# A change to a kernel

A Trainium2 kernel in Tile. Each change is traced through the code before it is run; then its result is given, and at the end why.

## The kernel

This version passes the check below.

~~~python
from contextlib import ExitStack
import concourse.bass as bass
import concourse.tile as tile
from concourse import mybir
from concourse.bass import ds, ts
from concourse.masks import make_identity, make_upper_triangular
from concourse._compat import with_exitstack
F32 = mybir.dt.float32
F32R = mybir.dt.float32r
F16 = mybir.dt.float16
I32 = mybir.dt.int32
U32 = mybir.dt.uint32
AF = mybir.ActivationFunctionType
ALU = mybir.AluOpType
AX = mybir.AxisListType
PSUM = bass.MemoryType.PSUM
DRAM = bass.MemoryType.DRAM
P = 128
B, L, C = 4, 512, 512
CC = C // P
CX = 256
D = 128
E, K, F = 64, 4, 128
NT = B * L // P
TB = L // P
NSH, H = 2, 512
HC = NSH * H // P
HG = 2
HT = 256
ND = 4
GU = CC * 2 * F
R2 = 25
NT1 = E + R2
NOV = B * L * K // P - 1
NJ = NT1 + NOV
NOV1 = 8
S_SCORES = 5.0
S_RANKS = 2.0
S_PLACES = 5.0
S_TABLE = 12.0
S_FIRST = 7.0
S_NEXT = 2.6
S_LAST = 40.0
NA = 1
LN_EPS = 1e-5
@with_exitstack
def flamingo_kernel(
    ctx: ExitStack,
    tc: tile.TileContext,
    x, ctxT, g_xattn, g_ffn, WqT, bq, WkT, bk,
    WrT, router_bias, affT, te_W1T, te_b1, te_W2T, te_b2,
    Wexp,
    out,
):
    nc = tc.nc
    xf = x.rearrange("b t c -> (b t) c")
    of = out.rearrange("b t c -> (b t) c")
    const = ctx.enter_context(tc.tile_pool(name="const", bufs=1))
    keep = ctx.enter_context(tc.tile_pool(name="keep", bufs=1))
    small = ctx.enter_context(tc.tile_pool(name="small", bufs=3))
    dram = ctx.enter_context(tc.tile_pool(name="dram", bufs=1, space=DRAM))
    xn2_dram = dram.tile([B * L + P, C + K], F32, name="xn2_dram")
    accs = [dram.tile([B * L + P, C], F32, name=f"acc{i}") for i in range(NA)]
    ps = ctx.enter_context(tc.tile_pool(name="ps", bufs=1, space=PSUM))
    def bank(tag="mm"):
        return ps.tile([P, 512], F32, tag=tag, name=tag, bufs=3)
    def mm3(o, a, b, start, stop):
        nc.tensor.matmul(o, lhsT=a[0], rhs=b[1], start=start, stop=False)
        nc.tensor.matmul(o, lhsT=a[0], rhs=b[0], start=False, stop=False)
        nc.tensor.matmul(o, lhsT=a[1], rhs=b[0], start=False, stop=stop)
    def split(dst, src, sub=None):
        nc.scalar.copy(dst[0], src)
        (sub or nc.vector).tensor_sub(dst[1], src, dst[0].bitcast(F32))
    spare = ctx.enter_context(tc.tile_pool(name="spare", bufs=1))
    route = ctx.enter_context(ExitStack())
    rpool = route.enter_context(tc.tile_pool(name="route", bufs=1, side="right"))
    apair = ctx.enter_context(tc.tile_pool(name="apair", bufs=2))
    wraw = ctx.enter_context(tc.tile_pool(name="wraw", bufs=2))
    attn = ctx.enter_context(ExitStack())
    acon = attn.enter_context(tc.tile_pool(name="acon", bufs=1))
    early = ctx.enter_context(ExitStack())
    hpool = early.enter_context(tc.tile_pool(name="early", bufs=1, side="right"))
    apool = attn.enter_context(tc.tile_pool(name="attn", bufs=1))
    xs = [keep.tile([P, TB, C], F32, tag=f"x{b}", name=f"x_{b}") for b in range(B)]
    ctx_t = []
    def load_x(b):
        for t in range(TB):
            nc.sync.dma_start(xs[b][:, t, :], xf[ts(b * TB + t, P), :])
    def load_ctx(b):
        c_t = hpool.tile([P, 2, L], F32, tag="ctx", name=f"ctx_{b}")
        if b:
            nc.sync.dma_start(c_t, ctxT[b].rearrange("(c p) n -> p c n", p=P))
        else:
            for c in range(2):
                nc.sync.dma_start(c_t[:, c, :], ctxT[b, ts(c, P), :])
        ctx_t.append(c_t)
    wqk = hpool.tile([P, 2, 2, D], F32, tag="A", name="wqk", bufs=4)
    nc.sync.dma_start(wqk[:, 0], WqT.rearrange("(c p) d -> p c d", p=P))
    nc.sync.dma_start(wqk[:, 1], WkT.rearrange("(c p) d -> p c d", p=P))
    load_ctx(0)
    load_x(0)
    bqk = hpool.tile([P, 2], F32, name="bqk")
    nc.sync.dma_start(bqk[:, 0:1], bq.rearrange("(d o) -> d o", o=1))
    nc.sync.dma_start(bqk[:, 1:2], bk.rearrange("(d o) -> d o", o=1))
    gates = const.tile([P, 2], F32, name="gates")
    nc.sync.dma_start(gates[:, 0:1], g_xattn.rearrange("(o d) -> o d", o=1).broadcast_to([P, 1]))
    nc.sync.dma_start(gates[:, 1:2], g_ffn.rearrange("(o d) -> o d", o=1).broadcast_to([P, 1]))
    load_ctx(1)
    load_x(1)
    load_x(2)
    load_x(3)
    ident = const.tile([P, P], F32, name="ident")
    make_identity(nc, ident)
    ones = const.tile([P, P], F32, name="ones")
    nc.gpsimd.memset(ones, 1.0)
    onesh = const.tile([P, P], F16, name="onesh")
    nc.gpsimd.memset(onesh, 1.0)
    tri = const.tile([P, P], F32, name="tri")
    make_upper_triangular(nc, tri, diag=False)
    before = const.tile([P, P], F16, name="before")
    nc.gpsimd.tensor_copy(before, tri)
    identh = const.tile([P, P], F16, name="identh")
    nc.gpsimd.tensor_copy(identh, ident)
    twice = const.tile([E, 2, E], F16, name="twice")
    for i in range(2):
        nc.gpsimd.tensor_copy(twice[:, i], ident[:E, :E])
    eps = const.tile([P, 1], F32, name="eps")
    nc.gpsimd.memset(eps, LN_EPS)
    first = const.tile([P, 1], F32, name="first")
    nc.scalar.activation(first, ones[:, 0:1], AF.Sqrt)
    def iota(name, shape, pattern, cm, dt=F32, base=0):
        i = const.tile(shape, I32, name=name + "_i")
        nc.gpsimd.iota(i, pattern=pattern, base=base, channel_multiplier=cm)
        f = const.tile(shape, dt, name=name)
        nc.gpsimd.tensor_copy(f, i)
        return f
    row = iota("row", [P, NJ], [[1, NJ]], 0, F16)
    part = iota("part", [P, 1], [[1, 1]], 1)
    tok = iota("tok", [P, NT], [[P, NT]], 1, base=1)
    void = iota("void", [P, 1], [[1, 1]], 1, base=B * L + 1)
    fulls = iota("fulls", [P, NT - 1], [[P, NT - 1]], 0, base=P)
    gap = iota("gap", [P, E], [[-1, E]], 0, base=E - 1)
    gapc = iota("gapc", [P, 1], [[1, 1]], -1, base=E - 1)
    wr_f = acon.tile([P, CC, E], F32, name="wr_f")
    nc.sync.dma_start(wr_f, WrT.rearrange("(c p) e -> p c e", p=P))
    rb = rpool.tile([P, E], F32, name="rb")
    nc.sync.dma_start(rb, router_bias.rearrange("(o e) -> o e", o=1).broadcast_to([P, E]))
    aff = rpool.tile([ND, E], F32, name="aff")
    nc.sync.dma_start(aff, affT)
    w1 = acon.tile([P, CC, HT], F32, name="w1")
    nc.sync.dma_start(w1, te_W1T.rearrange("(c p) f -> p c f", p=P))
    b1 = rpool.tile([P, HT // P], F32, name="b1")
    nc.sync.dma_start(b1, te_b1.rearrange("(c p) -> p c", p=P), allow_slow_non_contiguous=True)
    w2 = rpool.tile([P, HT // P, ND], F32, name="w2")
    nc.sync.dma_start(w2, te_W2T.rearrange("(c p) d -> p c d", p=P))
    b2 = rpool.tile([1, ND], F32, name="b2")
    nc.sync.dma_start(b2, te_b2.rearrange("(o d) -> o d", o=1))
    wqk2 = [hpool.tile([P, 2, 2, D], F32R, name=f"wqk{i}") for i in "hl"]
    split(wqk2, wqk)
    wr = [acon.tile([P, CC, 2, E], F32R, name=f"wr{i}") for i in "hl"]
    def split_router():
        for i in range(2):
            split([w[:, :, i, :] for w in wr], wr_f)
    def transposed(src, dst):
        pt = ps.tile([P, CC * P], F32, tag="tr", name="tr", bufs=2)
        for c in range(CC):
            nc.tensor.transpose(pt[:, ts(c, P)], src[:, ts(c, P)], ident)
        split(dst, pt.rearrange("p (c t) -> p c t", c=CC))
    mv1 = acon.tile([P, NT, 2], F32, name="mv1")
    r1 = acon.tile([P, NT], F32, name="r1")
    nm1 = acon.tile([P, NT], F32, name="nm1")
    def stats(b):
        for t in range(TB):
            st = small.tile([P, 6], F32, tag="bnst", name="bnst")
            nc.vector.bn_stats(st, xs[b][:, t, :])
            nc.vector.bn_aggr(mv1[:, b * TB + t, :], st)
    def rsqrt(out, v, scale, n):
        w, h, q = (
            small.tile([P, n], d, tag=f"rs{i}{n}", name=f"rs{i}", bufs=1) for i, d in enumerate([F32, I32, F32])
        )
        nc.vector.tensor_scalar(w, v, scale, LN_EPS, ALU.mult, ALU.add)
        nc.vector.tensor_single_scalar(h, w.bitcast(I32), 1, op=ALU.arith_shift_right)
        nc.vector.tensor_scalar(h, h, -1.0, float(0x5F3759DF), ALU.mult, ALU.add)
        y = h.bitcast(F32)
        for i in range(3):
            nc.vector.tensor_mul(q, y, y)
            nc.vector.scalar_tensor_tensor(q, q, -0.5, w, ALU.mult, ALU.mult)
            nc.vector.scalar_tensor_tensor(out, q, 1.5, y, ALU.add, ALU.mult)
            y = out
    def rstd(lo, hi):
        if lo:
            rsqrt(r1[:, lo:hi], mv1[:, lo:hi, 1], 1.0, hi - lo)
        else:
            nc.scalar.activation(r1[:, lo:hi], mv1[:, lo:hi, 1], AF.Sqrt, bias=eps)
            nc.vector.reciprocal(r1[:, lo:hi], r1[:, lo:hi])
        nc.vector.scalar_tensor_tensor(
            nm1[:, lo:hi], mv1[:, lo:hi, 0], -1.0, r1[:, lo:hi], ALU.mult, ALU.mult
        )
    xT = [[keep.tile([P, CC, L], F32R, tag=f"xT{b}{i}", name=f"xT_{b}{i}") for i in "hl"] for b in range(B)]
    xmT = rpool.tile([P, CC, B], F32, name="xmT")
    tg = const.tile([P, 2], F32, name="tg")
    ATs = {}
    def heads(b):
        cs = [v[:, 0:2, :] for v in xT[b]]
        if b:
            split(cs, ctx_t[b], nc.gpsimd)
        else:
            for c in range(2):
                split([v[:, c, :] for v in cs], ctx_t[b][:, c, :])
        qk = []
        for i in range(2):
            pq = bank()
            for c in range(2):
                mm3(pq, [w[:, i, c, :] for w in wqk2], [v[:, c, :] for v in cs], c == 0, c == 1)
            d = [hpool.tile([P, L], F32R, tag=f"qk{i}{j}", name=f"qk{i}{j}") for j in "hl"]
            nc.scalar.activation(d[0], pq, AF.Identity, bias=bqk[:, i : i + 1])
            nc.vector.scalar_tensor_tensor(
                d[1], pq, bqk[:, i : i + 1], d[0].bitcast(F32), ALU.add, ALU.subtract
            )
            qk.append(d)
        if 0 < b < B - 1:
            load_ctx(b + 1)
        return qk
    def normed(b):
        for t in range(TB):
            xn = hpool.tile([P, C], F32, tag="xn", name="xn", bufs=3)
            i = b * TB + t
            if b:
                nc.scalar.activation(
                    xn, xs[b][:, t, :], AF.Identity, bias=nm1[:, i : i + 1], scale=r1[:, i : i + 1]
                )
            else:
                nc.vector.tensor_scalar(
                    xn, xs[b][:, t, :], mv1[:, i, 0:1], r1[:, i : i + 1], ALU.subtract, ALU.mult
                )
            transposed(xn, [v[:, :, ts(t, P)] for v in xT[b]])
    def softmax(b, qk):
        ATs[b] = [apair.tile([P, CC, C], F32R, tag=f"AT{i}", name=f"AT{i}") for i in "hl"]
        As = []
        for m in range(CC):
            pe = bank()
            mm3(pe, [v[:, ts(m, P)] for v in qk[0]], qk[1], True, True)
            nmax = small.tile([P, 1], F32, tag="nmax", name="nmax")
            nc.vector.tensor_reduce(nmax, pe, AX.X, ALU.max, negate=True)
            A = hpool.tile([P, C], F32, tag="A", name="A", bufs=4)
            z = small.tile([P, 1], F32, tag="z", name="z")
            nc.scalar.activation(A, pe, AF.Exp, bias=nmax, accum_out=z)
            rz = small.tile([P, 1], F32, tag="rz", name="rz")
            nc.vector.reciprocal(rz, z)
            nc.vector.tensor_mul(rz, rz, tg[:, 0:1])
            if b or m % 2:
                nc.gpsimd.tensor_mul(A, A, rz.to_broadcast([P, C]))
            else:
                nc.vector.tensor_scalar(A, A, rz, None, ALU.mult)
            As.append(A)
        return As
    def turned(b, m, A):
        transposed(A, [v[:, :, ts(m, P)] for v in ATs[b]])
    mids = {}
    def attended(b, t):
        if t == 0:
            mids[b] = [small.tile([P, TB], F32, tag=f"mid{i}", name=f"mid{i}", bufs=2) for i in range(3)]
        sm, sq, nm = mids[b]
        px = bank("sh")
        for c in range(CC):
            mm3(px, [v[:, c, ts(t, P)] for v in xT[b]], [v[:, c, :] for v in ATs[b]], c == 0, c == CC - 1)
        xt = xs[b][:, t, :]
        nc.vector.scalar_tensor_tensor(xt, px, 1.0, xt, ALU.mult, ALU.add, accum_out=sm[:, t : t + 1])
        nc.vector.tensor_scalar(nm[:, t : t + 1], sm[:, t : t + 1], -1.0 / C, None, ALU.mult)
        junk = apool.tile([P, C], F32, tag="xn2", name="junk", bufs=3)
        nc.scalar.activation(junk, xt, AF.Square, bias=nm[:, t : t + 1], accum_out=sq[:, t : t + 1])
        if b == B - 1:
            scaled(b, t, t + 1)
        elif t == TB - 1:
            scaled(b, 0, TB)
    def scaled(b, lo, hi):
        _, sq, nm = mids[b]
        rsqrt(sq[:, lo:hi], sq[:, lo:hi], 1.0 / C, hi - lo)
        nc.vector.tensor_mul(nm[:, lo:hi], nm[:, lo:hi], sq[:, lo:hi])
    xsums = {}
    def renormed(b, t):
        _, r2, nm = mids[b]
        xn = apool.tile([P, C], F32, tag="xn2", name="xn2", bufs=3)
        nc.scalar.activation(
            xn, xs[b][:, t, :], AF.Identity, bias=nm[:, t : t + 1], scale=r2[:, t : t + 1]
        )
        nc.sync.dma_start(xn2_dram[ts(b * TB + t, P), :C], xn)
        transposed(xn, [v[:, :, ts(t, P)] for v in xT[b]])
        if t == 0:
            xsums[b] = [xn]
        elif t == 1:
            xsum = apool.tile([P, C], F32, tag="xsum", name="xsum")
            nc.gpsimd.tensor_add(xsum, xsums[b][0], xn)
            xsums[b] = [xsum]
        elif t == 2:
            nc.gpsimd.tensor_add(xsums[b][0], xsums[b][0], xn)
        elif b < B - 1:
            nc.gpsimd.tensor_add(xsums[b][0], xsums[b][0], xn)
        else:
            xsums[b].append(xn)
    def mean(b):
        pm = bank()
        for c in range(CC):
            for i, rows in enumerate(xsums[b]):
                nc.tensor.matmul(
                    pm[:, c : c + 1], lhsT=rows[:, ts(c, P)], rhs=ones[:, 0:1], start=i == 0,
                    stop=i == len(xsums[b]) - 1,
                )
        nc.vector.tensor_scalar(xmT[:, :, b : b + 1], pm[:, :CC].unsqueeze(2), 1.0 / L, None, ALU.mult)
    raws, n_raw = [wraw], [0]
    def next_raw(cols=slice(0, GU + C)):
        raw = raws[n_raw[0] % len(raws)].tile([P, GU + C], F32, tag="raw", name="raw")
        n_raw[0] += 1
        return raw[:, cols]
    def load_weights(idx):
        raw = next_raw()
        nc.gpsimd.indirect_dma_start(
            out=raw, out_offset=None, in_=Wexp,
            in_offset=bass.IndirectOffsetOnAxis(ap=idx, axis=0),
        )
        return raw
    def split_weights(gu, dn, raw):
        split(gu, raw[:, :GU])
        split(dn, raw[:, GU:])
    shw, shraw = [], {}
    gu_cols, dn_cols = slice(0, GU), slice(GU, GU + C)
    def shared_load(g, i, cols):
        shraw[i] = next_raw(cols)
        nc.sync.dma_start(shraw[i], Wexp[ts(E + g * HG + i, P), cols])
    def shared_split(i, cols):
        split([v[:, cols] for v in shw[i]], shraw[i])
    def shared_weights():
        for i in range(HG):
            shw.append([apair.tile([P, CC * C], F32R, tag=f"AT{j}", name=f"shw{j}") for j in "hl"])
            for cols in (gu_cols, dn_cols):
                shared_load(0, i, cols)
                shared_split(i, cols)
    def cleared():
        zero = acon.tile([P, C + K], F32, name="zero")
        nc.vector.memset(zero, 0.0)
        nc.sync.dma_start(xn2_dram[ds(B * L, P), :], zero)
        for a in accs:
            for i in range(NT + 1):
                nc.sync.dma_start(a[ts(i, P), :], zero[:, :C])
    def encoded(lo, hi):
        nb = hi - lo
        h1 = small.tile([P, HT // P, nb], F32, tag="h1", name="h1", bufs=1)
        pb = bank()
        p1 = [pb[:, ts(f, nb)] for f in range(HT // P)]
        p2, p3, p4 = pb[:nb, ds(16, ND)], pb[:ND, ds(24, nb)], pb[:, ds(E, nb * E)]
        for f in range(HT // P):
            for c in range(CC):
                nc.tensor.matmul(
                    p1[f], lhsT=w1[:, c, ts(f, P)], rhs=xmT[:, c, lo:hi], start=c == 0, stop=c == CC - 1
                )
        for f in range(HT // P):
            nc.scalar.activation(h1[:, f, :], p1[f], AF.Gelu, bias=b1[:, f : f + 1])
        for f in range(HT // P):
            nc.tensor.matmul(p2, lhsT=h1[:, f, :], rhs=w2[:, f, :], start=f == 0, stop=False)
        nc.tensor.matmul(p2, lhsT=ones[0:1, :nb], rhs=b2, start=False, stop=True)
        tmax = small.tile([nb, 1], F32, tag="tmax", name="tmax", bufs=1)
        nc.vector.tensor_reduce(tmax, p2, AX.X, ALU.max, negate=True)
        td = small.tile([nb, ND], F32, tag="td", name="td", bufs=1)
        tz = small.tile([nb, 1], F32, tag="tz", name="tz", bufs=1)
        nc.scalar.activation(td, p2, AF.Exp, bias=tmax, accum_out=tz)
        nc.vector.reciprocal(tz, tz)
        nc.vector.tensor_scalar(td, td, tz, 0.5, ALU.mult, ALU.mult)
        nc.tensor.transpose(p3, td, ident[:nb, :nb])
        tdT = rtmp.tile([ND, nb, P], F32, tag="tdT", name="tdT")
        nc.vector.tensor_copy(tdT, p3.unsqueeze(2).to_broadcast([ND, nb, P]))
        for b in range(nb):
            nc.tensor.matmul(p4[:, ts(b, E)], lhsT=tdT[:, b, :], rhs=aff, start=True, stop=True)
        return p4.rearrange("p (b e) -> p b e", b=nb)
    cums = {}
    eb = [P, TB, K, E]
    ohs = {}
    def logits(b):
        pl = bank()
        for c in range(CC):
            mm3(pl, [w[:, c].rearrange("p i e -> p (i e)") for w in wr], [v[:, c, :] for v in xT[b]],
                c == 0, c == CC - 1)
        lT = rtmp.tile([E, L], F32, tag="junk", name="lT", bufs=2)
        nc.scalar.copy(lT, pl[:E])
        plt = bank()
        for t in range(TB):
            nc.tensor.transpose(plt[:, ts(t, E)], lT[:, ts(t, P)], ident[:E, :E])
        nc.scalar.copy(lg[:, ts(b, TB), :], plt[:, : TB * E].rearrange("p (t e) -> p t e", t=TB))
    def scored(b, dom):
        tb = ts(b, TB)
        l = lg[:, tb, :]
        nc.vector.tensor_add(l, l, dom.to_broadcast([P, TB, E]))
        nc.gpsimd.tensor_add(sels[:, tb, :], l, rb.unsqueeze(1).to_broadcast([P, TB, E]))
    def marked(o, v):
        shape = [o.shape[0], o.shape[1], o.shape[2] // 2, 2]
        nc.vector.tensor_tensor(
            o.rearrange("p i (n u) -> p i n u", u=2),
            row[:, : o.shape[2]].rearrange("p (n u) -> p n u", u=2).unsqueeze(1).to_broadcast(shape),
            v.unsqueeze(2).to_broadcast(shape), ALU.is_equal,
        )
    def chosen(b):
        tb = ts(b, TB)
        sel = sels[:, tb, :]
        m8 = small.tile([P, TB, 8], F32, tag="m8", name="m8")
        i8 = small.tile([P, TB, 8], U32, tag="i8", name="i8")
        for t in range(TB):
            nc.vector.max(m8[:, t, :], sel[:, t, :])
            nc.vector.max_index(i8[:, t, :], m8[:, t, :], sel[:, t, :])
        idx = small.tile([P, TB, K, 2], F16, tag="idx", name="idx")
        nc.vector.tensor_copy(idx, i8[:, :, :K].unsqueeze(3).to_broadcast([P, TB, K, 2]))
        ohb = ohs[b] = rtmp.tile(eb, F16, tag="oh", name="oh", bufs=4)
        marked(ohb.rearrange("p t k e -> p (t k) e"), idx.rearrange("p t k i -> p (t k) i"))
    def ranked(b):
        tb = ts(b, TB)
        ohb = ohs[b]
        pr = bank()
        prv = pr[:, : TB * E].rearrange("p (t e) -> p t e", t=TB)
        for k in range(K):
            nc.tensor.matmul(prv, lhsT=before, rhs=ohb[:, :, k, :], start=k == 0, stop=False)
        if b:
            nc.tensor.matmul(
                prv, lhsT=onesh[0:1, :], rhs=cums[b - 1].unsqueeze(1).to_broadcast([1, TB, E]),
                start=False, stop=False,
            )
        for t in range(TB - 1):
            m = TB - 1 - t
            for k in range(K):
                nc.tensor.matmul(
                    prv[:, t + 1 :], lhsT=onesh,
                    rhs=ohb[:, t, k, :].unsqueeze(1).to_broadcast([P, m, E]), start=False,
                    stop=t == TB - 2 and k == K - 1,
                )
        pq = ps.tile([P, TB * 2 * P], F16, tag="mm", name="mmh", bufs=3)
        for i in range(TB * 2):
            nc.tensor.transpose(pq[:, ts(i, P)], ohb[:, i // 2, ds(i % 2 * 2, 2), :].rearrange("p k e -> p (k e)"), identh)
        nc.scalar.copy(ohT[:, b], pq)
        rank = rtmp.tile([P, TB, E], F16, tag="rank", name="rank", bufs=2)
        nc.scalar.copy(rank, prv)
        pc = bank()
        for t in range(TB):
            for k in range(K):
                nc.tensor.matmul(
                    pc[:1, :E], lhsT=onesh[:, 0:1], rhs=ohb[:, t, k, :], start=t == 0 and k == 0,
                    stop=t == TB - 1 and k == K - 1 and b == 0,
                )
        if b:
            nc.tensor.matmul(pc[:1, :E], lhsT=onesh[0:1, 0:1], rhs=cums[b - 1], start=False, stop=True)
        cums[b] = small.tile([1, E], F16, tag="cum", name="cum", bufs=2)
        nc.vector.tensor_copy(cums[b], pc[:1, :E])
        junk2 = rtmp.tile(eb, F16, tag="junk", name="junk2", bufs=2)
        nc.vector.tensor_tensor(junk2, ohb, rank.unsqueeze(2).to_broadcast(eb), ALU.mult)
        nc.vector.reduce_sum(rk[:, tb, :], junk2, AX.X)
        nc.vector.tensor_copy(rki[:, tb, :], rk[:, tb, :])
        nc.vector.tensor_single_scalar(qi[:, tb, :], rki[:, tb, :], 7, op=ALU.arith_shift_right)
        nc.vector.tensor_single_scalar(ri[:, tb, :], rki[:, tb, :], P - 1, op=ALU.bitwise_and)
        nc.vector.tensor_copy(qf[:, tb, :], qi[:, tb, :])
        nc.vector.tensor_copy(rh[:, tb], ri[:, tb, :].unsqueeze(3).to_broadcast([P, TB, K, 2]))
    late_sums = []
    def sums():
        while late_sums:
            nc.vector.reduce_sum(*late_sums.pop(), AX.X)
    def exps():
        lmax = rtmp.tile([P, NT], F32, name="lmax")
        nc.vector.tensor_reduce(lmax, lg, AX.X, ALU.max, negate=True)
        for i in range(NT):
            nc.scalar.activation(
                lg[:, i, :], lg[:, i, :], AF.Exp, bias=lmax[:, i : i + 1], accum_out=zs[:, i : i + 1]
            )
    def probed(b, i):
        half = [P, TB // 2, K, E]
        junk = rtmp.tile(half, F32, tag="junk", name="junk", bufs=2)
        sums()
        at = ds(b * TB + i * (TB // 2), TB // 2)
        nc.gpsimd.tensor_tensor(
            junk, ohs[b][:, ts(i, TB // 2)], lg[:, at, :].unsqueeze(2).to_broadcast(half), ALU.mult
        )
        late_sums.append((prob[:, at, :], junk))
    stats(0)
    rstd(0, TB)
    qk = heads(0)
    nc.scalar.activation(tg, gates, AF.Tanh)
    normed(0)
    As = {0: softmax(0, qk)}
    qk = heads(1)
    for m in range(CC):
        turned(0, m, As[0][m])
    stats(1)
    rstd(TB, 2 * TB)
    As[1] = softmax(1, qk)
    normed(1)
    for b in range(2, B):
        stats(b)
    rstd(2 * TB, NT)
    for b in range(B - 1):
        for t in range(TB):
            if b:
                renormed(b - 1, t)
            turned(b + 1, t, As[b + 1][t])
            attended(b, t)
            if b > 1 and t == 0:
                mean(b - 2)
            if b + 2 < B and t == 1:
                qk = heads(b + 2)
        if b + 2 < B:
            normed(b + 2)
            As[b + 2] = softmax(b + 2, qk)
        if b == 0:
            split_router()
    early.close()
    rtmp = route.enter_context(tc.tile_pool(name="rtmp", bufs=1, side="right"))
    def each(name, dt=F32, pool=rtmp):
        return pool.tile([P, NT, K], dt, tag=name, name=name)
    lg = rtmp.tile([P, NT, E], F32, name="lg")
    sels = rtmp.tile([P, NT, E], F32, name="sels")
    zs = rtmp.tile([P, NT], F32, name="zs")
    ohT = rtmp.tile([P, B, TB * 2 * P], F16, name="ohT")
    prob, rk = each("prob"), each("rk")
    rki, qi, ri = each("rki", I32), each("qi", I32), each("ri", I32)
    qf, rh = each("qf"), rtmp.tile([P, NT, K, 2], F16, name="rh")
    def shared_hidden(g, b, i, u, half, pp):
        w = shw[i]
        if not half:
            pp.append(bank("sh"))
        for c in range(half * 2, half * 2 + 2):
            mm3(pp[u], [v[:, ds(c * 2 * F + u * F, F)] for v in w], [v[:, c, :] for v in xT[b]],
                c == 0, c == CC - 1)
        if not half:
            return
        if not u:
            s = spare.tile([P, L], F32, tag="s0", name="s0", bufs=1)
            nc.scalar.activation(s, pp[0], AF.Silu)
            pp[0] = s
        else:
            s = pp[0]
            nc.vector.tensor_mul(s, s, pp[1])
            split([v[:, GU + C :] for v in w], s)
    def shared_out(g, b, t):
        po = bank("sh")
        for i in range(HG):
            w = shw[i]
            mm3(po, [v[:, ds(GU + C + t * P, P)] for v in w], [v[:, GU : GU + C] for v in w],
                i == 0, i == HG - 1)
        xt = xs[b][:, t, :]
        nc.vector.scalar_tensor_tensor(xt, po, tg[:, 1:2], xt, ALU.mult, ALU.add)
        if g == HC // HG - 1:
            if ends[0]:
                ends[0](b, t)
            else:
                ready[b, t] = 1
    ends, ready = [None], {}
    units, outs = [], []
    for g in range(HC // HG):
        more = g < HC // HG - 1
        for b in range(B):
            for i in range(HG):
                renew = more and b == B - 1
                pp = []
                for u in range(2):
                    units += [(1.3, shared_hidden, g, b, i, u, half, pp) for half in range(2)]
                    if outs:
                        units += outs
                        if g and not b:
                            for j in range(HG):
                                units += [(0.0, shared_load, g, j, dn_cols), (0.0, shared_split, j, dn_cols)]
                        outs = []
                    if renew and not u:
                        units.append((0.0, shared_load, g + 1, i, gu_cols))
                if renew:
                    units.append((0.0, shared_split, i, gu_cols))
            outs = [(1.3, shared_out, g, b, t) for t in range(TB)]
            if b == B - 1 and not more:
                units += outs
                outs = []
    total = sum(u[0] for u in units)
    done, at = [0.0], [0]
    def shared(us):
        while at[0] < len(units) and done[0] < us:
            w, f, *args = units[at[0]]
            f(*args)
            done[0] += w
            at[0] += 1
    mean(B - 3)
    for t in range(TB):
        renormed(B - 2, t)
        attended(B - 1, t)
        if t:
            renormed(B - 1, t - 1)
        if t == 0:
            dom = encoded(0, 2)
        if t == 1:
            shared_weights()
            cleared()
            for b in range(2):
                logits(b)
                scored(b, dom[:, b : b + 1, :])
        if t == 2:
            chosen(0)
        if t == 3:
            ranked(0)
            chosen(1)
    mean(B - 2)
    logits(2)
    renormed(B - 1, TB - 1)
    mean(B - 1)
    dom = encoded(2, 4)
    logits(B - 1)
    ranked(1)
    shared(S_SCORES)
    for b in range(2, B):
        scored(b, dom[:, b - 2 : b - 1, :])
    for b in range(2, B):
        chosen(b)
        shared(S_SCORES + S_RANKS * (2 * b + 1))
        ranked(b)
        shared(S_SCORES + S_RANKS * (2 * b + 2))
    exps()
    for b in range(B):
        for i in range(2):
            probed(b, i)
    attn.close()
    experts = ctx.enter_context(ExitStack())
    epool = experts.enter_context(tc.tile_pool(name="exp", bufs=1))
    slots = ctx.enter_context(ExitStack())
    shared(S_SCORES + S_RANKS * 2 * B + S_PLACES)
    spool = slots.enter_context(tc.tile_pool(name="slots", bufs=1))
    hrs = []
    for i in range(NT):
        hr = spool.tile([P, K, P], F16, tag="hr", name="hr", bufs=NT)
        marked(hr, rh[:, i])
        nc.scalar.activation(hr, hr, AF.Copy, scale=tok[:, i : i + 1])
        hrs.append(hr)
    def col(name, dt=F32, n=1):
        return spool.tile([E, n], dt, tag=name, name=name, bufs=1)
    pn = bank()
    nc.tensor.matmul(pn[:E, 0:1], lhsT=cums[B - 1], rhs=onesh[0:1, 0:1], start=True, stop=True)
    nc.tensor.matmul(pn[:E, ds(E, E)], lhsT=onesh[0:1, :E], rhs=cums[B - 1], start=True, stop=True)
    cnt = col("cnt")
    nc.vector.tensor_copy(cnt, pn[:E, 0:1])
    keys = col("keys", n=E)
    nc.vector.scalar_tensor_tensor(keys, pn[:E, ds(E, E)], float(E), gap[:E], ALU.mult, ALU.add)
    key = col("key")
    nc.vector.scalar_tensor_tensor(key, cnt, float(E), gapc[:E], ALU.mult, ALU.add)
    place = col("place")
    nc.vector.scalar_tensor_tensor(
        keys, keys, key, ones[:E, :E], ALU.is_gt, ALU.mult, accum_out=place
    )
    two = col("two")
    nc.vector.tensor_single_scalar(two, place, float(R2), op=ALU.is_lt)
    lim = col("lim")
    nc.vector.scalar_tensor_tensor(lim, two, -float(P), cnt, ALU.mult, ALU.add)
    over = col("over", n=NT - 1)
    nov = col("nov")
    nc.vector.scalar_tensor_tensor(
        over, fulls[:E, :], lim, ones[:E, : NT - 1], ALU.is_lt, ALU.mult, accum_out=nov
    )
    pv = bank()
    nc.tensor.matmul(pv[:E, 0:1], lhsT=tri[:E, :E], rhs=nov, start=True, stop=True)
    tiles = col("tiles", F16, 2)
    nc.vector.scalar_tensor_tensor(tiles[:, 0:1], place, float(R2), place, ALU.min, ALU.add)
    nc.vector.scalar_tensor_tensor(
        tiles[:, 1:2], pv[:E, 0:1], float(NT1 - 1), two, ALU.add, ALU.subtract
    )
    pd = bank()
    nc.tensor.matmul(pd[:, :2], lhsT=twice.rearrange("e i f -> e (i f)"), rhs=tiles, start=True, stop=True)
    pair = small.tile([P, 2, 2], F16, tag="pair", name="pair", bufs=1)
    nc.vector.memset(pair, 0.0)
    for i in range(2):
        nc.vector.tensor_copy(pair[ts(i, E), i, :], pd[ts(i, E), :2])
    def each_late(name, dt=F32):
        return each(name, dt, spool)
    pt = bank()
    for i in range(NT * 2):
        nc.tensor.matmul(
            pt[:, ts(i, 4)], lhsT=ohT[:, i // (2 * TB), ts(i % (2 * TB), P)],
            rhs=pair.rearrange("p i n -> p (i n)"), start=True, stop=True,
        )
    both = pt[:, : NT * K * 2].rearrange("p (t k n) -> p t k n", t=NT, k=K)
    base, far, jf = each_late("base"), each_late("far"), each_late("jf")
    nc.vector.tensor_copy(base, both[:, :, :, 0])
    nc.vector.tensor_scalar(far, base, float(2 * R2), 1.0, ALU.is_lt, ALU.add)
    nc.vector.tensor_tensor(far, qf, far, ALU.is_ge)
    nc.vector.tensor_sub(jf, both[:, :, :, 1], base)
    nc.vector.tensor_mul(jf, jf, far)
    nc.vector.tensor_add(base, base, qf)
    nc.vector.tensor_add(jf, jf, base)
    jh = spool.tile([P, NT, K, 2], F16, name="jh")
    nc.vector.tensor_copy(jh, jf.unsqueeze(3).to_broadcast([P, NT, K, 2]))
    spot = col("spot", F16, E)
    nc.vector.tensor_scalar(spot, row[:E, :E], place, None, ALU.is_equal)
    partb = col("partb", F16, P)
    nc.vector.tensor_scalar(partb, ones[:E, :], part[:E], None, ALU.mult)
    end = col("end")
    nc.vector.tensor_add(end, pv[:E, 0:1], nov)
    past = col("past", F16, NOV)
    nc.vector.tensor_scalar(past, row[:E, :NOV], end, None, ALU.is_ge)
    pe = bank()
    nc.tensor.matmul(pe[:, :E], lhsT=partb, rhs=spot, start=True, stop=True)
    nc.tensor.matmul(pe[:, ds(E, NOV)], lhsT=onesh[:E, :], rhs=past, start=True, stop=True)
    nc.tensor.matmul(pe[0:1, ds(E + NOV, 1)], lhsT=nov, rhs=ones[:E, 0:1], start=True, stop=True)
    n_ov = epool.tile([1, 1], I32, name="n_ov")
    nc.vector.tensor_copy(n_ov, pe[0:1, ds(E + NOV, 1)])
    wrow = spool.tile([P, E + NOV], F32, name="wrow")
    nc.vector.tensor_scalar(wrow, pe[:, : E + NOV], float(E - 1), float(P), ALU.min, ALU.mult)
    widx = epool.tile([P, E + NOV], I32, name="widx")
    nc.vector.tensor_scalar(widx, wrow, part, None, ALU.add)
    runs = [((i + 0.5) / R2, i, [2 * i, 2 * i + 1]) for i in range(R2)]
    runs += [((i + 0.5) / (E - R2), R2 + i, [2 * R2 + i]) for i in range(E - R2)]
    runs = [r[1:] for r in sorted(runs)] + [(E + i, [NT1 + i]) for i in range(NOV1)]
    def load_run(i):
        return load_weights(widx[:, i : i + 1])
    raw0 = [load_run(r[0]) for r in runs[:2]]
    sums()
    wts = rtmp.tile([P, NT, K], F32, name="wts")
    den = rtmp.tile([P, NT], F32, name="den")
    nc.vector.reciprocal(zs, zs)
    nc.vector.tensor_tensor(wts, prob, zs.unsqueeze(2).to_broadcast([P, NT, K]), ALU.mult)
    nc.vector.reduce_sum(den, wts, AX.X)
    nc.vector.tensor_scalar(den, den, 1e-8, None, ALU.add)
    nc.vector.reciprocal(den, den)
    nc.vector.tensor_tensor(wts, wts, den.unsqueeze(2).to_broadcast([P, NT, K]), ALU.mult)
    nc.vector.tensor_scalar(wts, wts, tg[:, 1:2], None, ALU.mult)
    nc.sync.dma_start(xn2_dram[: B * L, C:].rearrange("(i p) k -> p i k", p=P), wts)
    ptk = [bank() for _ in range(2)]
    for i in range(NT):
        hj = spool.tile([P, K, NJ], F16, tag="hj", name="hj", bufs=2)
        marked(hj, jh[:, i])
        for k in range(K):
            nc.tensor.matmul(
                ptk[k // 2][:, ds(k % 2 * NJ, NJ)], lhsT=hrs[i][:, k, :], rhs=hj[:, k, :],
                start=i == 0 and k % 2 == 0, stop=i == NT - 1 and k % 2 == 1,
            )
        if i % 4 == 3:
            shared(S_SCORES + S_RANKS * 2 * B + S_PLACES + S_TABLE * (i + 1) / NT)
    mine = epool.tile([P, NJ, K], F16, name="mine")
    toks = spool.tile([P, NJ, 2], F32, name="toks")
    for i in range(2):
        v = ptk[i][:, : 2 * NJ].rearrange("p (k j) -> p j k", k=2)
        nc.vector.tensor_single_scalar(mine[:, :, ts(i, 2)], v, 0.0, op=ALU.is_gt)
        nc.vector.reduce_sum(toks[:, :, i], v, AX.X)
    nc.vector.tensor_add(toks[:, :, 0], toks[:, :, 0], toks[:, :, 1])
    nc.vector.tensor_scalar(toks[:, :, 1], toks[:, :, 0], 0.0, void, ALU.is_equal, ALU.mult)
    tidx = epool.tile([P, NJ], I32, name="tidx")
    nc.vector.scalar_tensor_tensor(tidx, toks[:, :, 0], -1.0, toks[:, :, 1], ALU.add, ALU.add)
    slots.close()
    route.close()
    late = ctx.enter_context(ExitStack())
    n_raw[0] = 2
    raws[:] = [wraw, wraw, late.enter_context(tc.tile_pool(name="wraw2", bufs=1, side="right"))]
    epool2 = late.enter_context(tc.tile_pool(name="exp2", bufs=2, side="right"))
    n_over = nc.values_load(n_ov[0:1, 0:1], min_val=0, max_val=NOV)
    def rows_of(j):
        xg = epool2.tile([P, C + K], F32, tag="xg", name="xg", bufs=3)
        nc.gpsimd.indirect_dma_start(
            out=xg, out_offset=None, in_=xn2_dram,
            in_offset=bass.IndirectOffsetOnAxis(ap=tidx[:, j : j + 1], axis=0),
        )
        return j, xg
    def turned_rows(j, xg):
        xgT = [epool2.tile([P, CC, P], F32R, tag=f"xgT{i}", name=f"xgT{i}", bufs=2) for i in "hl"]
        transposed(xg, xgT)
        junk = small.tile([P, K], F32, tag="junkw", name="junkw")
        wt = small.tile([P, 1], F32, tag="wt", name="wt", bufs=5)
        nc.vector.scalar_tensor_tensor(junk, xg[:, C:], 1.0, mine[:, j, :], ALU.mult, ALU.mult, accum_out=wt)
        return xgT, wt
    def weights_of(raw):
        gu = [epool2.tile([P, GU], F32R, tag=f"gu{j}", name=f"gu{j}", bufs=2) for j in "hl"]
        dn = [epool2.tile([P, C], F32R, tag=f"dn{j}", name=f"dn{j}", bufs=3) for j in "hl"]
        split_weights(gu, dn, raw)
        return gu, dn
    def hidden_of(xgT, gu):
        pg = ps.tile([P, 512], F32, tag="mm", name="pg", bufs=3)
        for c in range(CC):
            mm3(pg[:, : 2 * F], [v[:, c, :] for v in xgT], [v[:, ts(c, 2 * F)] for v in gu],
                c == 0, c == CC - 1)
        s = epool2.tile([P, F], F32, tag="se", name="se", bufs=2)
        nc.scalar.activation(s, pg[:, :F], AF.Silu)
        nc.vector.tensor_mul(s, s, pg[:, F : 2 * F])
        return pg, s
    def turned_hidden(pg, s):
        nc.tensor.transpose(pg[:, ds(2 * F, P)], s, ident)
        h = [epool2.tile([P, P], F32R, tag=f"he{i}", name=f"he{i}", bufs=2) for i in "hl"]
        split(h, pg[:, ds(2 * F, P)])
        return h
    def outputs_of(j, h, dn, wt):
        py = bank()
        mm3(py, h, dn, True, True)
        y = epool2.tile([P, C], F32, tag="y", name="y", bufs=2)
        nc.scalar.activation(y, py, AF.Copy, scale=wt)
        nc.gpsimd.indirect_dma_start(
            out=accs[scattered[0] % NA], out_offset=bass.IndirectOffsetOnAxis(ap=tidx[:, j : j + 1], axis=0),
            in_=y, in_offset=None, compute_op=ALU.add,
        )
        scattered[0] += 1
    scattered = [0]
    def routed(runs, between=lambda n: None, first=False):
        steps = [(r, j) for r, (i, tiles) in enumerate(runs) for j in tiles]
        load = lambda r: load_run(runs[r][0])
        n_of, n_runs = len(steps), len(runs)
        raw = dict(enumerate(raw0)) if first else {r: load(r) for r in range(min(2, n_runs))}
        rows = {n: rows_of(steps[n][1]) for n in range(min(4, n_of))}
        ws = {0: weights_of(raw.pop(0))}
        if first:
            shared(done[0] + S_FIRST)
        turn = {n: turned_rows(*rows.pop(n)) for n in range(min(2, n_of))}
        if first:
            shared(done[0] + S_NEXT)
        hid = {}
        for n, (r, j) in enumerate(steps):
            if n == 0 or steps[n - 1][0] != r:
                if r + 2 < n_runs:
                    raw[r + 2] = load(r + 2)
                if r + 1 < n_runs:
                    ws[r + 1] = weights_of(raw.pop(r + 1))
            xgT, wt = turn.pop(n)
            hid[n] = hidden_of(xgT, ws[r][0]), wt
            h = turned_hidden(*hid[n - 1][0]) if n else None
            if n + 2 < n_of:
                turn[n + 2] = turned_rows(*rows.pop(n + 2))
            if n + 4 < n_of:
                rows[n + 4] = rows_of(steps[n + 4][1])
            between(n + 1)
            if n:
                outputs_of(steps[n - 1][1], h, ws[steps[n - 1][0]][1], hid.pop(n - 1)[1])
        h = turned_hidden(*hid[n][0])
        outputs_of(j, h, ws[r][1], hid[n][1])
    n_tiles = sum(len(r[1]) for r in runs)
    at0, at1 = done[0] + S_FIRST + S_NEXT, total - S_LAST
    pe = {mybir.EngineType.PE}
    with tc.manual_schedule(engines=pe):
        routed(runs, lambda n: shared(at0 + (at1 - at0) * n / n_tiles), True)
    shared(at1 + 12.0)
    with tc.If(n_over > NOV1):
        with tc.manual_schedule(engines=pe):
            routed([(E + i, [NT1 + i]) for i in range(NOV1, NOV)])
    late.close()
    last = ctx.enter_context(tc.tile_pool(name="last", bufs=4, side="right"))
    def stored(b, t):
        ready[b, t] = ready.get((b, t), 0) + 1
        if ready[b, t] == 2:
            nc.sync.dma_start(of[ts(b * TB + t, P), :], xs[b][:, t, :])
    loads = {}
    for b in range(B):
        for i, a in enumerate(accs):
            yk = loads[b, i] = last.tile([P, TB, C], F32, tag="yk", name="yk")
            nc.sync.dma_start(yk, a[ds(b * L, L), :].rearrange("(t p) c -> p t c", p=P))
    def summed(b):
        for t in range(TB):
            for i in range(NA):
                nc.vector.tensor_add(xs[b][:, t, :], xs[b][:, t, :], loads[b, i][:, t, :])
            stored(b, t)
    ends[0] = stored
    for b in range(B):
        shared(done[0] + 5.0)
        summed(b)
    shared(total)
def kernel(**inputs):
    import numpy as np
    import concourse.bacc as bacc
    from concourse.bass_utils import run_bass_kernel_spmd
    a = {n: np.asarray(v) for n, v in inputs.items()}
    def chunked(g, u, d):
        n = g.shape[0]
        gu = np.stack([g.reshape(n, CC, P, F), u.reshape(n, CC, P, F)], axis=3)
        return np.concatenate([gu.transpose(0, 2, 1, 3, 4).reshape(n, P, GU), d], axis=2)
    def hidden(w):
        return w.reshape(NSH, C, H // F, F).transpose(0, 2, 1, 3).reshape(HC, C, F)
    experts = np.concatenate(
        [
            chunked(a["L0_ffn_Wg"], a["L0_ffn_Wu"], a["L0_ffn_Wd"]),
            chunked(hidden(a["L0_ffn_Sg"]), hidden(a["L0_ffn_Su"]), a["L0_ffn_Sd"].reshape(HC, F, C)),
        ]
    ).reshape((E + HC) * P, GU + C)
    arrays = {
        "x": a["x"],
        "ctxT": a["ctx_1024"].transpose(0, 2, 1),
        "g_xattn": a["g_xattn"],
        "g_ffn": a["g_ffn"],
        "WqT": a["L0_xattn_Wq"].T,
        "bq": a["L0_xattn_bq"],
        "WkT": a["L0_xattn_Wk"].T,
        "bk": a["L0_xattn_bk"],
        "WrT": a["L0_ffn_Wr"].T,
        "router_bias": a["L0_ffn_router_bias"],
        "affT": a["L0_ffn_affinity"].T,
        "te_W1T": a["L0_ffn_te_W1"].T,
        "te_b1": a["L0_ffn_te_b1"],
        "te_W2T": a["L0_ffn_te_W2"].T,
        "te_b2": a["L0_ffn_te_b2"],
        "experts": experts,
    }
    arrays = {f"in_{n}": np.ascontiguousarray(v) for n, v in arrays.items()}
    nc = bacc.Bacc("TRN2", target_bir_lowering=False, num_devices=1)
    args = [
        nc.dram_tensor(n, v.shape, mybir.dt.from_np(v.dtype), kind="ExternalInput").ap()
        for n, v in arrays.items()
    ]
    args.append(nc.dram_tensor("out_0", (B, L, C), F32, kind="ExternalOutput").ap())
    with tile.TileContext(nc) as tc:
        flamingo_kernel(tc, *args)
    r = run_bass_kernel_spmd(nc, [arrays], core_ids=[0])
    return r.results[0]["out_0"]
~~~

## The check

Each version is built for the chip and then run in the instruction-level simulator with its race detector on. The run must end, and the outputs must be finite and agree with the reference within bounds. A version can fail by a data race, a semaphore race, a deadlock, NaN or inf, wrong values, a read of memory that it has not written, or a refusal by the build. The simulator fills memory that was never written with NaN and refuses most reads of bytes that still belong to an earlier tile. Tile gives a tile its slot at its first write; tiles of one tag take their slots in the order in which the code first writes them, while other ready work may be reordered; a deadlock over slots is found when the kernel is built.

## Change 1, to the kernel above

~~~diff
--- before.py
+++ after.py
@@ -34,6 +34,7 @@
 NOV = B * L * K // P - 1
 NJ = NT1 + NOV
 NOV1 = 8
+XPOOL = 2
 S_SCORES = 5.0
 S_RANKS = 2.0
 S_PLACES = 5.0
@@ -47,7 +48,7 @@
 def flamingo_kernel(
     ctx: ExitStack,
     tc: tile.TileContext,
-    x, ctxT, g_xattn, g_ffn, WqT, bq, WkT, bk,
+    x, xcols, ctxT, g_xattn, g_ffn, WqT, bq, WkT, bk,
     WrT, router_bias, affT, te_W1T, te_b1, te_W2T, te_b2,
     Wexp,
     out,
@@ -71,6 +72,8 @@
     def split(dst, src, sub=None):
         nc.scalar.copy(dst[0], src)
         (sub or nc.vector).tensor_sub(dst[1], src, dst[0].bitcast(F32))
+    def split_in(hi, lo, sub=None):
+        split([hi, lo], lo.bitcast(F32), sub)
     spare = ctx.enter_context(tc.tile_pool(name="spare", bufs=1))
     route = ctx.enter_context(ExitStack())
     rpool = route.enter_context(tc.tile_pool(name="route", bufs=1, side="right"))
@@ -82,23 +85,22 @@
     hpool = early.enter_context(tc.tile_pool(name="early", bufs=1, side="right"))
     apool = attn.enter_context(tc.tile_pool(name="attn", bufs=1))
     xs = [keep.tile([P, TB, C], F32, tag=f"x{b}", name=f"x_{b}") for b in range(B)]
-    ctx_t = []
+    xT = [[keep.tile([P, CC, L], F32R, tag=f"xT{b}{i}", name=f"xT_{b}{i}") for i in "hl"] for b in range(B)]
+    ctx_t = {}
     def load_x(b):
         for t in range(TB):
             nc.sync.dma_start(xs[b][:, t, :], xf[ts(b * TB + t, P), :])
+    def load_cols(b):
+        for c in range(CC):
+            nc.sync.dma_start(xT[b][1][:, c, :].bitcast(F32), xcols[b, ts(c, P), :])
     def load_ctx(b):
-        c_t = hpool.tile([P, 2, L], F32, tag="ctx", name=f"ctx_{b}")
-        if b:
-            nc.sync.dma_start(c_t, ctxT[b].rearrange("(c p) n -> p c n", p=P))
-        else:
-            for c in range(2):
-                nc.sync.dma_start(c_t[:, c, :], ctxT[b, ts(c, P), :])
-        ctx_t.append(c_t)
+        ctx_t[b] = [hpool.tile([P, 2, L], F32R, tag=f"ctx{i}", name=f"ctx{i}_{b}", bufs=2) for i in "hl"]
+        for c in range(2):
+            nc.sync.dma_start(ctx_t[b][1][:, c, :].bitcast(F32), ctxT[b, ts(c, P), :])
     wqk = hpool.tile([P, 2, 2, D], F32, tag="A", name="wqk", bufs=4)
     nc.sync.dma_start(wqk[:, 0], WqT.rearrange("(c p) d -> p c d", p=P))
     nc.sync.dma_start(wqk[:, 1], WkT.rearrange("(c p) d -> p c d", p=P))
     load_ctx(0)
-    load_x(0)
     bqk = hpool.tile([P, 2], F32, name="bqk")
     nc.sync.dma_start(bqk[:, 0:1], bq.rearrange("(d o) -> d o", o=1))
     nc.sync.dma_start(bqk[:, 1:2], bk.rearrange("(d o) -> d o", o=1))
@@ -106,9 +108,9 @@
     nc.sync.dma_start(gates[:, 0:1], g_xattn.rearrange("(o d) -> o d", o=1).broadcast_to([P, 1]))
     nc.sync.dma_start(gates[:, 1:2], g_ffn.rearrange("(o d) -> o d", o=1).broadcast_to([P, 1]))
     load_ctx(1)
-    load_x(1)
-    load_x(2)
-    load_x(3)
+    for b in range(2):
+        load_cols(b)
+        load_x(b)
     ident = const.tile([P, P], F32, name="ident")
     make_identity(nc, ident)
     ones = const.tile([P, P], F32, name="ones")
@@ -127,7 +129,7 @@
     eps = const.tile([P, 1], F32, name="eps")
     nc.gpsimd.memset(eps, LN_EPS)
     first = const.tile([P, 1], F32, name="first")
-    nc.scalar.activation(first, ones[:, 0:1], AF.Sqrt)
+    nc.scalar.activation(first, ones[:, 0:1], AF.Exp)
     def iota(name, shape, pattern, cm, dt=F32, base=0):
         i = const.tile(shape, I32, name=name + "_i")
         nc.gpsimd.iota(i, pattern=pattern, base=base, channel_multiplier=cm)
@@ -168,7 +170,7 @@
         split(dst, pt.rearrange("p (c t) -> p c t", c=CC))
     mv1 = acon.tile([P, NT, 2], F32, name="mv1")
     r1 = acon.tile([P, NT], F32, name="r1")
-    nm1 = acon.tile([P, NT], F32, name="nm1")
+    shift = const.tile([P, NT], F32, name="shift")
     def stats(b):
         for t in range(TB):
             st = small.tile([P, 6], F32, tag="bnst", name="bnst")
@@ -188,56 +190,41 @@
             nc.vector.scalar_tensor_tensor(out, q, 1.5, y, ALU.add, ALU.mult)
             y = out
     def rstd(lo, hi):
-        if lo:
-            rsqrt(r1[:, lo:hi], mv1[:, lo:hi, 1], 1.0, hi - lo)
-        else:
-            nc.scalar.activation(r1[:, lo:hi], mv1[:, lo:hi, 1], AF.Sqrt, bias=eps)
-            nc.vector.reciprocal(r1[:, lo:hi], r1[:, lo:hi])
-        nc.vector.scalar_tensor_tensor(
-            nm1[:, lo:hi], mv1[:, lo:hi, 0], -1.0, r1[:, lo:hi], ALU.mult, ALU.mult
-        )
-    xT = [[keep.tile([P, CC, L], F32R, tag=f"xT{b}{i}", name=f"xT_{b}{i}") for i in "hl"] for b in range(B)]
+        rsqrt(r1[:, lo:hi], mv1[:, lo:hi, 1], 1.0, hi - lo)
+        nc.vector.tensor_scalar(shift[:, lo:hi], mv1[:, lo:hi, 0], tg[:, 0:1], -1.0, ALU.mult, ALU.mult)
+        nc.vector.tensor_mul(shift[:, lo:hi], shift[:, lo:hi], r1[:, lo:hi])
     xmT = rpool.tile([P, CC, B], F32, name="xmT")
     tg = const.tile([P, 2], F32, name="tg")
     ATs = {}
     def heads(b):
-        cs = [v[:, 0:2, :] for v in xT[b]]
-        if b:
-            split(cs, ctx_t[b], nc.gpsimd)
-        else:
-            for c in range(2):
-                split([v[:, c, :] for v in cs], ctx_t[b][:, c, :])
+        cs = ctx_t.pop(b)
+        for c in range(2):
+            split_in(*[v[:, c, :] for v in cs], nc.gpsimd if b > 1 else nc.vector)
         qk = []
         for i in range(2):
             pq = bank()
             for c in range(2):
                 mm3(pq, [w[:, i, c, :] for w in wqk2], [v[:, c, :] for v in cs], c == 0, c == 1)
-            d = [hpool.tile([P, L], F32R, tag=f"qk{i}{j}", name=f"qk{i}{j}") for j in "hl"]
+            d = [hpool.tile([P, L], F32R, tag=f"qk{i}{j}", name=f"qk{i}{j}", bufs=2) for j in "hl"]
             nc.scalar.activation(d[0], pq, AF.Identity, bias=bqk[:, i : i + 1])
             nc.vector.scalar_tensor_tensor(
                 d[1], pq, bqk[:, i : i + 1], d[0].bitcast(F32), ALU.add, ALU.subtract
             )
             qk.append(d)
-        if 0 < b < B - 1:
-            load_ctx(b + 1)
+        if b + 2 < B:
+            load_ctx(b + 2)
+            load_cols(b + 2)
+            load_x(b + 2)
         return qk
-    def normed(b):
-        for t in range(TB):
-            xn = hpool.tile([P, C], F32, tag="xn", name="xn", bufs=3)
-            i = b * TB + t
-            if b:
-                nc.scalar.activation(
-                    xn, xs[b][:, t, :], AF.Identity, bias=nm1[:, i : i + 1], scale=r1[:, i : i + 1]
-                )
-            else:
-                nc.vector.tensor_scalar(
-                    xn, xs[b][:, t, :], mv1[:, i, 0:1], r1[:, i : i + 1], ALU.subtract, ALU.mult
-                )
-            transposed(xn, [v[:, :, ts(t, P)] for v in xT[b]])
+    def columns(b):
+        for c in range(CC):
+            split_in(*[v[:, c, :] for v in xT[b]], nc.gpsimd if c % XPOOL else nc.vector)
     def softmax(b, qk):
         ATs[b] = [apair.tile([P, CC, C], F32R, tag=f"AT{i}", name=f"AT{i}") for i in "hl"]
         As = []
         for m in range(CC):
+            if b == 1:
+                turned(0, m, As0[m])
             pe = bank()
             mm3(pe, [v[:, ts(m, P)] for v in qk[0]], qk[1], True, True)
             nmax = small.tile([P, 1], F32, tag="nmax", name="nmax")
@@ -248,7 +235,7 @@
             rz = small.tile([P, 1], F32, tag="rz", name="rz")
             nc.vector.reciprocal(rz, z)
             nc.vector.tensor_mul(rz, rz, tg[:, 0:1])
-            if b or m % 2:
+            if b > 1:
                 nc.gpsimd.tensor_mul(A, A, rz.to_broadcast([P, C]))
             else:
                 nc.vector.tensor_scalar(A, A, rz, None, ALU.mult)
@@ -265,7 +252,10 @@
         for c in range(CC):
             mm3(px, [v[:, c, ts(t, P)] for v in xT[b]], [v[:, c, :] for v in ATs[b]], c == 0, c == CC - 1)
         xt = xs[b][:, t, :]
-        nc.vector.scalar_tensor_tensor(xt, px, 1.0, xt, ALU.mult, ALU.add, accum_out=sm[:, t : t + 1])
+        i = b * TB + t
+        nc.vector.scalar_tensor_tensor(
+            xt, px, r1[:, i : i + 1], xt, ALU.mult, ALU.add, accum_out=sm[:, t : t + 1]
+        )
         nc.vector.tensor_scalar(nm[:, t : t + 1], sm[:, t : t + 1], -1.0 / C, None, ALU.mult)
         junk = apool.tile([P, C], F32, tag="xn2", name="junk", bufs=3)
         nc.scalar.activation(junk, xt, AF.Square, bias=nm[:, t : t + 1], accum_out=sq[:, t : t + 1])
@@ -474,34 +464,30 @@
             junk, ohs[b][:, ts(i, TB // 2)], lg[:, at, :].unsqueeze(2).to_broadcast(half), ALU.mult
         )
         late_sums.append((prob[:, at, :], junk))
+    qk = heads(0)
+    qk1 = heads(1)
+    nc.scalar.activation(tg, gates, AF.Tanh)
+    As0 = softmax(0, qk)
+    columns(0)
     stats(0)
     rstd(0, TB)
-    qk = heads(0)
-    nc.scalar.activation(tg, gates, AF.Tanh)
-    normed(0)
-    As = {0: softmax(0, qk)}
-    qk = heads(1)
-    for m in range(CC):
-        turned(0, m, As[0][m])
-    stats(1)
-    rstd(TB, 2 * TB)
-    As[1] = softmax(1, qk)
-    normed(1)
-    for b in range(2, B):
-        stats(b)
-    rstd(2 * TB, NT)
+    As = {1: softmax(1, qk1)}
+    columns(1)
     for b in range(B - 1):
         for t in range(TB):
             if b:
                 renormed(b - 1, t)
             turned(b + 1, t, As[b + 1][t])
             attended(b, t)
+            if t == 1:
+                stats(b + 1)
+                rstd((b + 1) * TB, (b + 2) * TB)
             if b > 1 and t == 0:
                 mean(b - 2)
             if b + 2 < B and t == 1:
                 qk = heads(b + 2)
         if b + 2 < B:
-            normed(b + 2)
+            columns(b + 2)
             As[b + 2] = softmax(b + 2, qk)
         if b == 0:
             split_router()
@@ -845,7 +831,10 @@
     def summed(b):
         for t in range(TB):
             for i in range(NA):
-                nc.vector.tensor_add(xs[b][:, t, :], xs[b][:, t, :], loads[b, i][:, t, :])
+                nc.vector.scalar_tensor_tensor(
+                    xs[b][:, t, :], loads[b, i][:, t, :], shift[:, b * TB + t : b * TB + t + 1], xs[b][:, t, :],
+                    ALU.add, ALU.add,
+                )
             stored(b, t)
     ends[0] = stored
     for b in range(B):
@@ -871,6 +860,7 @@
     ).reshape((E + HC) * P, GU + C)
     arrays = {
         "x": a["x"],
+        "xcols": a["x"].transpose(0, 2, 1),
         "ctxT": a["ctx_1024"].transpose(0, 2, 1),
         "g_xattn": a["g_xattn"],
         "g_ffn": a["g_ffn"],
~~~

### Trace

**1. Diff, hunk by hunk.**
- `XPOOL = 2`: a constant that picks the engine in `columns`.
- Signature and `arrays`: new input `xcols`, which is x transposed to [B, C, L], placed after `x` in both.
- `split_in(hi, lo)`: an in-place split.
- `xT` creation moves up. `load_cols` DMAs into the low half of `xT[b]`.
- `load_ctx`: tag `ctx` (bufs 1) becomes `ctxh` and `ctxl`, bufs=2 each.
- Loads: batches 0 and 1 up front, the others from `heads`.
- `first` uses Exp. `nm1` goes, and `shift` [P, NT] is added in `const`.
- `rstd`: `rsqrt` only, plus `shift`.
- `heads`: reads ctx tiles; the `qk` tags get bufs=2.
- `normed` and its tag `xn` (bufs 3) go; `columns` replaces it.
- `softmax`: `turned(0, m, As0[m])` inside for b == 1.
- `attended`: scalar `r1[:, i : i + 1]` replaces 1.0.
- Main sequence: reordered. `summed`: adds `shift`.

**2. Algebra.** The old product was `sum_j (x_j - mu) r A_ij`. Each row of A sums to tanh(g), since `rz` is multiplied by `tg[:, 0:1]`. The product therefore equals `r * sum_j x_j A_ij - r*mu*tanh(g)`. `attended` applies r. `shift` is mean * tg * -1 * r. The missing term is equal for every channel of a token, and the second norm subtracts the token mean through `nm`, so `sq` and `xn2` do not depend on it. `summed` computes (load + shift) + xs once, as NA = 1. Values agree.

**3. New input and indices.** `xcols[b, ts(c, P), :]` is [128, 512], and the target `xT[b][1][:, c, :]` is [128, 512]. Channel c*128+p lands at partition p, block c, the layout that `transposed` used to give. `args` follows dict order: x, xcols, ctxT, which matches the signature.

**4. In-place split.** `split([hi, lo], lo.bitcast(F32), sub)`: ScalarE copies lo to hi, then the subtraction writes lo from lo and hi, element over itself. Could the subtraction overtake the copy's read of lo? It also reads `dst[0]`, which the copy writes, so Tile orders it after the copy. Both operands are SBUF, so GpSimd is legal, and both start at partition 0. Every byte of lo comes from the DMA first. For ctx, both c blocks are loaded and both split.

**5. Names.** `rstd` and `softmax` use `tg`. It is assigned before any call, and written by `nc.scalar.activation(tg, gates, AF.Tanh)` before `softmax(0, qk)`. `As0` is bound before `softmax(1, qk1)`. `ctx_t.pop(b)` finds 0 and 1 from the top. Key 2 is loaded in `heads(0)` and key 3 in `heads(1)`.

**6. Slots.** Tag A has 4 slots: wqk, then As0 m=0,1,2, then m=3 takes wqk's slot once `split(wqk2, wqk)` has read it. In `softmax(1)`, `turned(0, 0)` reads As0[0] before the new A of m=0 is written, and the same holds for m=1 to 3. `softmax(2)` runs after `turned(1, 0..3)` in trip b=0. For ctx, ctx_2 takes ctx_0's slot after `heads(0)`'s matmuls, and ctx_3 takes ctx_1's. For qk with two buffers, heads 0 and 1 coexist and heads 2 waits for `softmax(0)`, which is earlier code. For AT, `turned(2, 0)` at b=1 reuses AT_0, whose last reader `attended(0, 3)` is earlier. There is no cycle.

**7. Statistics before residual.** Does `stats` ever read an updated x? `stats(0)` precedes the loop. `stats(1)` runs at b=0, t=1, before `attended(1, 0)`. `stats(2)` and `stats(3)` run at b=1 and b=2, also before their own batch is updated. `r1` columns 12 to 15 are written at b=2, before `attended(3, 0)`. The 4 columns per call cover all 16.

**8. Space while `early` is open.** Growth is not small. ctx goes from 4096 to 2*2*4096 = 16384. qk goes from 8192 to 16384. xn gives back 6144. The net is +14336 bytes per partition. Everything open together, with 32-byte padding:
- const: ident, ones, tri 1536; onesh, before, identh, twice 1024; gates, eps, first, tg 128; row 608+320; part, void, gapc 192; tok and fulls 256; gap 512; shift 64. Total 4640.
- keep: x 4*8192 and xT 8*8192. Total 98304.
- small: about 2496 over all its tags.
- spare: 2048. route: 256+256+32+32+32+64 = 672.
- apair: 2 tags * 2 * 8192 = 32768. wraw: 2 * 6144 = 12288.
- acon: wr_f 1024, w1 4096, wr 4096, mv1 128, r1 64, zero 2080. Total 11488.
- attn: xn2 3*2048 and xsum 2048. Total 8192.
- early: ctx 16384, A 8192, bqk 32, wqk2 4096, qk 16384. Total 45088.

Running: 4640, 102944, 105440, 107488, 108160, 140928, 153216, 164704, 172896, 217984.

The Trainium skill's SBUF page gives 224 KiB active less 16 KiB of descriptor scratch, so 229376 - 16384 = 212992. The total is 4992 bytes above that.

**9. Is every term live together?** `early` closes after the main attention loop, with `early.close()`. `attn` closes much later, at `attn.close()`. `hpool` sits on the right side above `rpool`, and the left stack holds const, keep, small, spare, apair, wraw, acon and apool. Both sides share one partition. Even dropping all of `small` (2496) leaves 215488, still over. The excess would vanish only if an open pool such as `wraw`, unused in this phase, claimed no space.

**10. The same method on the passing phases.** Old early phase: 217984 - 14336 = 203648, as shift and nm1 cancel. Expert phase: const to wraw without route is 152544, plus `exp` 32+1216+512+608 = 2368, `wraw2` 6144 and `exp2` 6240+8192+16384+12288+1024+2048+4096 = 50272. That gives 211328, inside 212992 by 1664. The method is consistent with the passing kernel, which already sits close to the limit. The new early phase exceeds that phase by 6656.

**11. Remaining places.** PSUM tags are unchanged. `scalar_tensor_tensor` in `attended` has one PSUM input, `px`, and a pointer scalar in SBUF. In `summed` both tensors are in SBUF at partition 0. A float32 DMA into a bitcast float32r tile involves no cast, and the matmul's low half is rewritten through its float32r view. How the builder judges the earlier float32 write is not shown.

**12. Weighing.** Values, order and slots closed. The one open finding is space: 217984 bytes wanted with `early` and `attn` both open, against about 208 KiB. It would be met at build, before any run. The doubt is whether the allocator charges every open pool in full. The forecast is a refusal for lack of SBUF space.

Verdict before the run: the build refuses it (chance of passing: 23 in 100).

### Result

The version was refused by the build.

~~~text
ValueError: Not enough space for pool "attn" with 8 kb per partition, max_allocated=0 in MemoryType.SB. There was 3.0625 kb per partition left
  Pool allocated at kernel.py:86
  line 888, in kernel: flamingo_kernel(tc, *args)
~~~

## Why change 1 failed

Another version passed the same check. Against the failing version (the hunks that bear on the fault; 5 others are left out):

~~~diff
--- before.py
+++ after.py
@@ -34,7 +34,14 @@
 NOV = B * L * K // P - 1
 NJ = NT1 + NOV
 NOV1 = 8
-XPOOL = 2
+XP0 = 0
+XP1 = 0
+XP2 = 2
+AS0 = 1
+AS1 = 2
+AS2 = 2
+ST0 = 0
+RB = 2
 S_SCORES = 5.0
 S_RANKS = 2.0
 S_PLACES = 5.0
@@ -90,27 +95,33 @@
     def load_x(b):
         for t in range(TB):
             nc.sync.dma_start(xs[b][:, t, :], xf[ts(b * TB + t, P), :])
-    def load_cols(b):
+    def load_split(dst, src, sub):
+        raw = hpool.tile([P, L], F32, tag="raws", name="raws", bufs=RB)
+        nc.sync.dma_start(raw, src)
+        split(dst, raw, sub)
+    def columns(b):
         for c in range(CC):
-            nc.sync.dma_start(xT[b][1][:, c, :].bitcast(F32), xcols[b, ts(c, P), :])
-    def load_ctx(b):
+            load_split(
+                [v[:, c, :] for v in xT[b]], xcols[b, ts(c, P), :],
+                nc.gpsimd if c >= [XP0, XP1, XP2, XP2][b] else nc.vector,
+            )
+    def load_ctx(b, sub):
         ctx_t[b] = [hpool.tile([P, 2, L], F32R, tag=f"ctx{i}", name=f"ctx{i}_{b}", bufs=2) for i in "hl"]
         for c in range(2):
-            nc.sync.dma_start(ctx_t[b][1][:, c, :].bitcast(F32), ctxT[b, ts(c, P), :])
+            load_split([v[:, c, :] for v in ctx_t[b]], ctxT[b, ts(c, P), :], sub)
     wqk = hpool.tile([P, 2, 2, D], F32, tag="A", name="wqk", bufs=4)
     nc.sync.dma_start(wqk[:, 0], WqT.rearrange("(c p) d -> p c d", p=P))
     nc.sync.dma_start(wqk[:, 1], WkT.rearrange("(c p) d -> p c d", p=P))
-    load_ctx(0)
+    wqk2 = [hpool.tile([P, 2, 2, D], F32R, name=f"wqk{i}") for i in "hl"]
+    split(wqk2, wqk)
+    load_ctx(0, nc.vector)
     bqk = hpool.tile([P, 2], F32, name="bqk")
     nc.sync.dma_start(bqk[:, 0:1], bq.rearrange("(d o) -> d o", o=1))
     nc.sync.dma_start(bqk[:, 1:2], bk.rearrange("(d o) -> d o", o=1))
     gates = const.tile([P, 2], F32, name="gates")
     nc.sync.dma_start(gates[:, 0:1], g_xattn.rearrange("(o d) -> o d", o=1).broadcast_to([P, 1]))
     nc.sync.dma_start(gates[:, 1:2], g_ffn.rearrange("(o d) -> o d", o=1).broadcast_to([P, 1]))
-    load_ctx(1)
-    for b in range(2):
-        load_cols(b)
-        load_x(b)
+    load_ctx(1, nc.vector)
     ident = const.tile([P, P], F32, name="ident")
     make_identity(nc, ident)
     ones = const.tile([P, P], F32, name="ones")
@@ -198,27 +207,24 @@
     ATs = {}
     def heads(b):
         cs = ctx_t.pop(b)
-        for c in range(2):
-            split_in(*[v[:, c, :] for v in cs], nc.gpsimd if b > 1 else nc.vector)
         qk = []
         for i in range(2):
             pq = bank()
             for c in range(2):
                 mm3(pq, [w[:, i, c, :] for w in wqk2], [v[:, c, :] for v in cs], c == 0, c == 1)
-            d = [hpool.tile([P, L], F32R, tag=f"qk{i}{j}", name=f"qk{i}{j}", bufs=2) for j in "hl"]
+            if b:
+                d = [hpool.tile([P, L], F32R, tag=f"qk{i}{j}", name=f"qk{i}{j}") for j in "hl"]
+            else:
+                raw = wraw.tile([P, GU + C], F32R, tag="raw", name="qk0")
+                d = [raw[:, ts(j, L)] for j in range(2)]
             nc.scalar.activation(d[0], pq, AF.Identity, bias=bqk[:, i : i + 1])
             nc.vector.scalar_tensor_tensor(
                 d[1], pq, bqk[:, i : i + 1], d[0].bitcast(F32), ALU.add, ALU.subtract
             )
             qk.append(d)
         if b + 2 < B:
-            load_ctx(b + 2)
-            load_cols(b + 2)
-            load_x(b + 2)
+            load_ctx(b + 2, nc.gpsimd)
         return qk
-    def columns(b):
-        for c in range(CC):
-            split_in(*[v[:, c, :] for v in xT[b]], nc.gpsimd if c % XPOOL else nc.vector)
     def softmax(b, qk):
         ATs[b] = [apair.tile([P, CC, C], F32R, tag=f"AT{i}", name=f"AT{i}") for i in "hl"]
         As = []
@@ -326,12 +335,13 @@
                 shared_load(0, i, cols)
                 shared_split(i, cols)
     def cleared():
-        zero = acon.tile([P, C + K], F32, name="zero")
+        zero = spare.tile([P, C], F32, tag="s0", name="zero", bufs=1)
         nc.vector.memset(zero, 0.0)
-        nc.sync.dma_start(xn2_dram[ds(B * L, P), :], zero)
+        for cols in (ds(0, C), ds(C, K)):
+            nc.sync.dma_start(xn2_dram[ds(B * L, P), cols], zero[:, : cols.size])
         for a in accs:
             for i in range(NT + 1):
-                nc.sync.dma_start(a[ts(i, P), :], zero[:, :C])
+                nc.sync.dma_start(a[ts(i, P), :], zero)
     def encoded(lo, hi):
         nb = hi - lo
         h1 = small.tile([P, HT // P, nb], F32, tag="h1", name="h1", bufs=1)
~~~

The message reports that pool `attn` needs 8 KiB per partition, with 3.0625 KiB (3136 bytes) left: short by 5056 bytes. `attn` holds `xn2` (3 × 2048) and `xsum` (2048), and it opens while `early` is live.

The change grew `early`:
- Context went from one 4096-byte buffer to `ctxh` and `ctxl` with `bufs=2`, 16384 bytes.
- The four `qk` tags went from 8192 to 16384 bytes with `bufs=2`.
- Removing `xn` gave back 6144 bytes.

The net growth is 14336 bytes. `shift` in `const` replaces `nm1` in `acon` at equal size.

The rule is inferred from the amount left, which the sum of the open pools on both sides meets to within 160 bytes: every open pool on either side shares one partition budget. The 224 KiB less 16 KiB comes from the SBUF skill page.

In the repair, `d` for b = 0 lives in a `wraw` tile and the `qk` tags return to one buffer (−8192). `zero` moves into `spare`'s existing `s0` slot (−2080). `raws` with `RB = 2` adds 4096. The net saving is 6176 bytes, more than the 5056 missing, so the shortage is cured.

On a chip. The build refuses this version, so no program exists and nothing reaches a chip.

The trace in hindsight. The forecast was right. Steps 8 to 10 decided it by summing all pools open together.

False numbers:
- Step 8, "small: about 2496": that is the old kernel's sum. With `rstd(2 * TB, NT)` gone, the three n = 8 `rsqrt` tags (96 bytes) vanish, leaving 2400.
- Step 8, "The total is 4992 bytes above that": the message gives 8192 − 3136 = 5056. With 2400 the listed pools other than `attn` sum to 209696, against 209856 implied by the message and 212992. The printed code does not explain the 160 bytes.
- Step 10, "const to wraw without route is 152544" and "211328, inside 212992 by 1664": these count `shift` (64 bytes), which the passing kernel does not have in `const`, since its `nm1` lies in `acon` and is closed by then. By the same method its expert phase is 152480 in the first sum and 211264 in all, inside by about 1,550. The 6656 that follows rests on the same figure.

The result settles step 9's doubt: the unused `wraw` is charged in full. Step 11's doubt about a float32 write to a float32r tile stays open (not run).

To carry over. When a change raises `bufs` or splits one tile into two in a pool, add up in bytes every pool open at the same time, both sides, and compare with about 212,800 per partition.
